# A change to a kernel

A Trainium2 kernel in raw Bass. Each change is traced through the code before it is run; then its result is given, and at the end why.

## The inputs

From the reference program:

~~~python
kernel_name = 'mk_xattn_ffn_d2_seqx_r8_8b6f01'
~~~

The reference program's inputs, by name, type and shape:

~~~text
x: float32 [4, 256, 512]
ctx_1024: float32 [4, 64, 128]
_lenS2: int32 [4]
mask_SxS2_ff0: float32 [256, 64]
L0_ffn_gate_q: int32 [1792, 512]
L0_ffn_gate_s: float32 [1792, 4]
L0_ffn_up_q: int32 [1792, 512]
L0_ffn_up_s: float32 [1792, 4]
L0_ffn_down_q: int32 [512, 1792]
L0_ffn_down_s: float32 [512, 14]
L1_xattn_L_sy: float32 [64, 64]
L1_xattn_L_gy_w: float32 [64, 128]
L1_xattn_L_gy_b: float32 [64]
L1_xattn_L_yy_w: float32 [512, 64]
L1_xattn_L_yy_b: float32 [512]
L1_xattn_L_ys: float32 [256, 512]
L1_xattn_L_ss: float32 [256, 64]
L1_xattn_L_gs_w: float32 [256, 128]
L1_xattn_L_gs_b: float32 [256]
L1_xattn_Wa_s: float32 [64, 64]
L1_xattn_Wa_h: float32 [64, 128]
L1_xattn_ba: float32 [64]
L1_xattn_conv_w: float32 [10, 1, 101]
L1_xattn_Wa_f: float32 [64, 10]
L1_xattn_va: float32 [64]
L1_ffn_gate_w: float32 [16, 512]
L1_ffn_u: float32 [896, 512]
L1_ffn_g: float32 [896, 512]
L1_ffn_d: float32 [512, 896]
~~~

## The kernel

This version passes the check below. Parts that the changes do not touch are left out, as marked.

~~~python
from contextlib import ExitStack
import numpy as np
import concourse.bass as bass
from concourse import mybir
ALU = mybir.AluOpType
ACT = mybir.ActivationFunctionType
F32 = mybir.dt.float32
F16 = mybir.dt.float16
BF16 = mybir.dt.bfloat16
I32 = mybir.dt.int32
U32 = mybir.dt.uint32
AX = mybir.AxisListType
P = 128
B, S, H = 4, 256, 512
T, D = 64, 128
NCH = 2
CL = S // NCH
KT = H // P
HEADS, HD = 32, 16
I0, IT0 = 1792, 14
NE, EI = 16, 56
I1, IT1 = NE * EI, NE * EI // P
J = 64
KW = 101
FCH = 10
TH = T // 2
NF = T
BIG = 1.0e30
EPS = 1e-5
def shape_constants():
# ... lines 31 to 49 left out
    fwd4 = np.tile(fwd.T, (B, 1))
# ... lines 51 to 53 left out
    return {
# ... lines 55 to 60 left out
        "c_iota": np.tile(np.arange(NE, dtype=f32), (P, 1)),
        "c_time": np.tile(np.arange(T, dtype=f32), (B, 1)),
        "c_time2": np.stack([np.tile(np.arange(TH), B), np.tile(np.arange(TH, T), B)]).astype(f32),
        "c_gatescale": np.stack([np.where(np.arange(P) < J, 1.0, 2.0), np.ones(P)], 1).astype(f32),
        "c_batchsel": (bm[None] == four).astype(f32),
        "c_half_batch": np.concatenate([np.repeat(np.eye(2), B, 1), np.tile(-2 * BIG * (np.arange(B)[None] != four), (1, 2))]).astype(f32),
    }
def build(nc, a, out):
    with ExitStack() as ctx:
        def sb(name, shape, dt=F32):
            return ctx.enter_context(nc.sbuf_tensor(name, shape, dt))
        def sem(name):
            return ctx.enter_context(nc.semaphore(name))
        x_sb = sb("x_sb", [P, NCH * B, H])
        xn = sb("xn", [P, 2, H])
        xT = sb("xT", [P, KT, B * CL])
# ... lines 77 to 81 left out
        krep = sb("krep", [P, KT, B, T])
        headsel = sb("headsel", [P, 8])
        kbd = sb("kbd", [P, 2, 512])
# ... lines 85 to 88 left out
        wbig = sb("wbig", [P, 2 * KT * I0 + IT0 * H])
        sscale = sb("sscale", [P, 2, I0])
        interT = sb("interT", [P, IT0, B * CL])
        tanh_sb = sb("tanh_sb", [P, 2, 512])
        act_sb = sb("act_sb", [P, 2, 512])
        otmp = act_sb[:, 0, :]
        lys = sb("lys", [P, KT, 256])
        gbias = sb("gbias", [P, 2])
        gscale = sb("gscale", [P, 2])
# ... lines 98 to 120 left out
        enc = sb("enc", [P, P])
        enc3 = sb("enc3", [P, 3, P], BF16)
        hg = sb("hg", [P, 2, 256])
        hg3 = interT[:, 7:9, :].rearrange("p a n -> p (a n)").bitcast(BF16)[:, 0:1536].rearrange("p (j h g) -> p j h g", j=3, h=2)
        hy = sb("hy", [P, 2, J])
        onesb = sb("onesb", [P, P], BF16)
        lens = sb("lens", [B, 1], I32)
# ... lines 128 to 168 left out
        reuse = sscale[:].rearrange("p a b -> p (a b)")
# ... lines 170 to 172 left out
        rin_free = rin[:].rearrange("p l b -> p (l b)").rearrange("p (g n) -> p g n", g=4)
        scores = [interT[:, 0:4, :], rin_free]
        pT = [interT[:, 4:6, :], reuse[:, 0:1024].rearrange("p (i n) -> p i n", i=2)]
        xT_tile = reuse[:, 1024:1536].rearrange("p (k t) -> p k t", k=KT)
        more = interT[:, 6:13, :].rearrange("p a n -> p (a n)").rearrange("p (i n) -> p i n", i=2)
        scales = [sscale[:, 0, :], sscale[:, 1, :], more[:, 0, :], more[:, 1, :]]
        ahist2 = ahist.rearrange("p (i two) b -> p i two b", two=2)
        shist2 = shist.rearrange("p (i two) b -> p i two b", two=2)
        rin2 = rin[:].rearrange("p (i two) b -> p i two b", two=2)
        bank = [ctx.enter_context(nc.psum_tensor(f"bank{i}", [P, 512], F32)) for i in range(8)]
        nw = KT * I0
        wg = wbig[:, 0:nw].rearrange("p (k o) -> p k o", k=KT)
        wu = wbig[:, nw:2 * nw].rearrange("p (k o) -> p k o", k=KT)
        wd = wbig[:, 2 * nw:].rearrange("p (k o) -> p k o", k=IT0)
        m1 = KT * I1
        w1g = wbig[:, 0:m1].rearrange("p (k o) -> p k o", k=KT)
        w1u = wbig[:, m1:2 * m1].rearrange("p (k o) -> p k o", k=KT)
# ... lines 190 to 193 left out
        names = """vareps_ready mv_ready rstd_ready x_in attn_in w0_in sc_in rec_in setup_in w1_in fin_in out_done
            gdeq_in ln_ready tr_done xT_ready chain pchain achain
            kbd_ready score_done score_read sub_done exp_done pt_done pt_copied av_part attn_done
            deq0 deq1 gu_done th_done inter_done down_done x_added
            rec_done rin_ready
            vbd_zero setup_v setup_mm setup_ps setup_cp setup_a mask_ready scale_ready
            pre_done th_s th_full th_lo_ready eb_done et_done mx_ready eh_ready ex_ready el_ready sum_done ah_done hg_done rinv_ready ahn_ready
# ... lines 201 to 208 left out
        SETUP = 25
        DPART = [(0, 3), (3, 6), (6, 9), (9, 12), (12, 14)]
        STEPS = 10
        def scores_of(k):
            return scores[k % 2 if k < B else 1]
        def ln_of(k):
            return k if k < B else B + k
        def attention_bank(k, kind, n):
            if k < B:
                return bank[2 * kind + n % 2]
            return bank[(k + (0, 1, 1 + KT)[kind] + (n % 4)) % 2]
        def chunk_steps(c, tile_steps):
            tiles = [tile_steps(c * B + b) for b in range(B)]
            for b in range(B):
                for j in range(STEPS):
                    if c == 0 and b > 0 and j < STEPS // 2:
                        continue
                    next(tiles[b])
                    yield
                    if c == 0 and b + 1 < B and j >= STEPS // 2:
                        next(tiles[b + 1])
                        yield
        @block.sync
        def _(sp):
            for c in range(NCH):
                sp.dma_start(x_sb[:, c * B:(c + 1) * B, :], a["x"][:, c * CL:(c + 1) * CL, :].rearrange("b p h -> p b h")).then_inc(x_in[c], 16)
                if c == 0:
                    sp.dma_start(ident[:], a["c_ident"]).then_inc(s["attn_in"], 16)
                    sp.dma_start(headsel[:], a["c_headsel"]).then_inc(s["attn_in"], 16)
                    sp.dma_start(krep[:], a["krep"]).then_inc(s["attn_in"], 16)
                    sp.dma_start(mask_sb[:], a["mask_SxS2_ff0"].rearrange("(c p) t -> p c t", p=P)).then_inc(s["attn_in"], 16)
                    sp.wait_ge(s["vbd_zero"], 1)
                    for b in range(B):
                        v = a["ctx_1024"][b].rearrange("t (g d) -> t g d", g=8)
                        for h in range(2):
                            sp.dma_start(vbd[h * T:(h + 1) * T, b, :, h * 17:h * 17 + HD], v).then_inc(s["attn_in"], 16)
            for i, (dst, src) in enumerate(((wg, a["gate_qT"]), (wu, a["up_qT"]), (wd, a["down_qT"]))):
                sp.dma_start(dst.bitcast(I32), src.rearrange("(k p) o -> p k o", p=P)).then_inc(w_in[i], 16)
            for n in range(8 + len(DPART)):
                if n >= 4:
                    sp.wait_ge(s["deq0"], n - 3)
                if n < 8:
                    src = a["gate_sT"] if n < 4 else a["up_sT"]
                    sp.dma_start(scales[n % 4], src[n % 4:n % 4 + 1, :].partition_broadcast(P)).then_inc(w_sc[n % 4], 16)
                else:
                    i0, i1 = DPART[n - 8]
                    sp.dma_start(scales[n % 4][:, 0:(i1 - i0) * H],
                                 a["down_sT"][i0:i1, :].rearrange("g h -> (g h)").unsqueeze(0).partition_broadcast(P)).then_inc(w_sc[n % 4], 16)
            sp.dma_start(lys[:], a["LysT"].rearrange("(k p) o -> p k o", p=P)).then_inc(s["rec_in"], 16)
            sp.dma_start(gbias[:], a["gsb2"]).then_inc(s["rec_in"], 16)
            sp.dma_start(gscale[:], a["c_gatescale"]).then_inc(s["rec_in"], 16)
            small_loads = [(ctxT[:], a["ctxT"]), (wahT[:], a["WahT"]), (lgsT[:], a["LgsT"]), (lgyT[:], a["LgyT"]),
                           (lssT[:], a["LssT"]), (lsyT[:], a["LsyT"]), (convw[:], a["convw"]),
                           (wafT[:], a["WafT"]), (fwd[:], a["c_fwd"]), (inv[:], a["c_inv"]), (ker[:], a["c_ker"]),
                           (lens[:], a["lens"]), (time[:], a["c_time"]), (time2[:], a["c_time2"]),
                           (bsel_f[:], a["c_batchsel"]), (etl_f[2:2 + B, :], a["c_batchsel"]), (etr_f[:], a["c_half_batch"])]
            for h in range(2):
                small_loads.append((ba2[h * J:(h + 1) * J, :], a["ba"]))
                small_loads.append((va2[h * J:(h + 1) * J, :], a["va"]))
                small_loads.append((wasT[:, h * J:(h + 1) * J], a["WasT"]))
                small_loads.append((lens2[h:h + 1, :], a["lens"].rearrange("b o -> o b")))
            assert len(small_loads) == SETUP
            for dst, src in small_loads:
                sp.dma_start(dst, src).then_inc(s["setup_in"], 16)
            for dst, src in ((bgy[:], a["bgy"]), (gwT[:], a["gwT"].rearrange("(k p) e -> p k e", p=P)), (iota[:], a["c_iota"])):
                sp.dma_start(dst, src).then_inc(s["fin_in"], 16)
            sp.wait_ge(s["down_done"], 2 * B)
            for dst, src in ((w1g, a["g1T"]), (w1u, a["u1T"]), (w1d, a["d1T"])):
                sp.dma_start(dst, src.rearrange("(k p) o -> p k o", p=P)).then_inc(s["w1_in"], 16)
            for dst, src in ((expert, a["c_expert"]), (lyy[0:J, :], a["LyyT"]), (lyy[J:J + 1, :], a["byy"])):
                sp.dma_start(dst, src).then_inc(s["w1_in"], 16)
            for k in range(NCH * B):
                c, b = divmod(k, B)
                sp.wait_ge(s["x_added"], 2 * B + 2 * B * c + B + b + 1)
                sp.dma_start(out[b, c * CL:(c + 1) * CL, :], x_sb[:, k, :]).then_inc(s["out_done"], 16)
            sp.wait_ge(s["out_done"], 16 * NCH * B)
        @block.gpsimd
        def _(pool):
            nc.gpsimd.memset(vbd[:], 0.0).then_inc(s["pchain"], 1)
            nc.gpsimd.memset(onesb[:], 1.0)
            nc.gpsimd.memset(minus_half[:], -0.5)
            pool.wait_ge(s["pchain"], 1)
            nc.gpsimd.memset(vbd[0:T, :, :, 16:17], 1.0).then_inc(s["pchain"], 1)
            pool.wait_ge(s["pchain"], 2)
            nc.gpsimd.memset(vbd[T:P, :, :, 33:34], 1.0).then_inc(s["vbd_zero"], 1)
            def rstd_of(n):
                pool.wait_ge(s["mv_ready"], n + 1)
                nc.gpsimd.tensor_scalar(vareps[:], mv[:, n % 2, 1:2], EPS, None, ALU.add).then_inc(s["vareps_ready"], 1)
                pool.wait_ge(s["vareps_ready"], n + 1)
                nc.gpsimd.tensor_tensor(rstd[:, n % 2, :], vareps[:], minus_half[:], ALU.pow).then_inc(s["rstd_ready"], 1)
            pool.wait_ge(s["attn_in"], 16 * 12)
            for k in range(NCH * B):
                b = k % B
                rstd_of(ln_of(k))
                for kt in range(KT):
                    n = k * KT + kt
                    if n >= 2:
                        pool.wait_ge(s["score_done"], n - 1)
                    nc.gpsimd.tensor_tensor(
                        kbd[:, n % 2, :].rearrange("p (h t) -> p h t", h=8),
                        krep[:, kt, b, :].unsqueeze(1).broadcast_to([P, 8, T]),
                        headsel[:].unsqueeze(2).broadcast_to([P, 8, T]), ALU.mult).then_inc(s["kbd_ready"], 1)
                if k == B - 1:
                    for j in range(B, 2 * B):
                        rstd_of(j)
            for j in range(3 * B, 6 * B):
                rstd_of(j)
            pool.wait_ge(s["setup_in"], 16 * SETUP)
            nc.gpsimd.tensor_scalar(lssT[:, 0:J], lssT[:, 0:J], 0.5, None, ALU.mult)
            nc.gpsimd.tensor_scalar(lssT[:, 2 * J:4 * J], lssT[:, 2 * J:4 * J], 0.5, None, ALU.mult)
            nc.gpsimd.tensor_scalar(lsyT[:], lsyT[:], 0.5, None, ALU.mult)
            nc.gpsimd.tensor_scalar(wasT[:], wasT[:], 0.5, None, ALU.mult)
            nc.gpsimd.tensor_scalar(lgsT[:, J:2 * J], lgsT[:, J:2 * J], 2.0, None, ALU.mult).then_inc(s["scale_ready"], 1)
            nc.gpsimd.memset(xs[:], 0.0)
            nc.gpsimd.memset(s2[:], 0.0).then_inc(s["s_ready"], 1)
            nc.gpsimd.memset(sh[:], 0.0)
            nc.gpsimd.memset(sl[:], 0.0).then_inc(s["sl_ready"], 1)
            nc.gpsimd.memset(vah[:], 0.0)
            nc.gpsimd.memset(vae[:], 0.0).then_inc(s["pchain"], 1)
            pool.wait_ge(s["deq0"], 8 + len(DPART))
            pool.wait_ge(s["pchain"], 3)
            nc.gpsimd.memset(uT[J:J + 1, :, :], 1.0).then_inc(s["pchain"], 1)
            pool.wait_ge(s["pchain"], 4)
            nc.gpsimd.tensor_copy(vah[0:J, 0, :], va2[0:J, 0:1].broadcast_to([J, TH]))
            nc.gpsimd.tensor_copy(vae[0:J, 0, :], va2[0:J, 0:1].broadcast_to([J, B])).then_inc(s["pchain"], 1)
            pool.wait_ge(s["pchain"], 5)
            nc.gpsimd.tensor_copy(vah[J:P, 1, :], va2[J:P, 0:1].broadcast_to([J, TH]))
            nc.gpsimd.tensor_copy(vae[J:P, 1, :], va2[J:P, 0:1].broadcast_to([J, B])).then_inc(s["setup_v"], 1)
            pool.wait_ge(s["setup_v"], 1)
            nc.gpsimd.tensor_copy(identb[:], ident[:]).then_inc(s["hist_done"], 4)
            with pool.Fori(0, S // 2) as i:
                for par in range(2):
                    l = i * 2 + par
                    pool.wait_ge(s["s_ready"], l + 1)
                    nc.gpsimd.tensor_copy(shist2[:, bass.ds(i, 1), par, :], s2[:, par:par + 1, :]).then_inc(s["kept"], 1)
                    pool.wait_ge(s["rinv_ready"], l + 1)
                    nc.gpsimd.tensor_tensor(ahist2[:, bass.ds(i, 1), par, :].rearrange("p one (o b) -> p (one o) b", o=2),
# ... lines 346 to 350 left out
        def _(dve):
            chain = [0]
            def link(ins):
                chain[0] += 1
                ins.then_inc(s["chain"], 1)
                dve.wait_ge(s["chain"], chain[0])
            def layernorm(n, k):
                if n >= 2:
                    dve.wait_ge(s["tr_done"], n - 1)
                q = n % 2
                link(nc.vector.bn_stats(stats[:, q, :], x_sb[:, k, :]))
                nc.vector.bn_aggr(mv[:, q, :], stats[:, q, :]).then_inc(s["mv_ready"], 1)
                dve.wait_ge(s["rstd_ready"], n + 1)
                nc.vector.tensor_scalar(xn[:, q, :], x_sb[:, k, :], mv[:, q, 0:1], rstd[:, q, 0:1],
                                        ALU.subtract, ALU.mult).then_inc(s["ln_ready"], 1)
            def dequantise(n):
                dve.wait_ge(w_in[min(n // 4, 2)], 16)
                dve.wait_ge(w_sc[n % 4], 16 * (n // 4 + 1))
                if n < 8:
                    w = (wg if n < 4 else wu)[:, n % 4, :]
                    sc_ap = scales[n % 4]
                else:
                    i0, i1 = DPART[n - 8]
                    w = wd[:, i0:i1, :].rearrange("p k o -> p (k o)")
                    sc_ap = scales[n % 4][:, 0:(i1 - i0) * H]
                nc.vector.tensor_tensor(w, w.bitcast(I32), sc_ap, ALU.mult).then_inc(s["deq0"], 1)
            def attention(k):
                c, b = divmod(k, B)
                sc = scores_of(k)
                yield
                for kt in range(KT):
                    n = k * KT + kt
                    dve.wait_ge(s["score_done"], n + 1)
                    before = k - (2 if c == 0 else 1)
                    if kt == 0 and before >= 0:
                        dve.wait_ge(s["pt_done"], 4 * (before + 1))
                    v = sc[:, kt, :].rearrange("p (h t) -> p h t", h=8)
                    link(nc.vector.scalar_tensor_tensor(
                        v, attention_bank(k, 1, n)[:].rearrange("p (h t) -> p h t", h=8), 0.25,
                        mask_sb[:, c:c + 1, :].broadcast_to([P, 8, T]), ALU.mult, ALU.add))
                    sc_max = smax[:, kt * 8:(kt + 1) * 8]
                    link(nc.vector.tensor_reduce(sc_max, v, AX.X, ALU.max))
                    nc.vector.tensor_tensor(v, v, sc_max.unsqueeze(2).broadcast_to([P, 8, T]), ALU.subtract).then_inc(s["sub_done"], 1)
                    if kt == 2 and b + 1 < B:
                        layernorm(ln_of(k + 1), k + 1)
                    yield
                for g in range(4):
                    if c == 0 and b > 0:
                        dequantise(4 * (b - 1) + g)
                    yield
                dve.wait_ge(s["av_part"], 4 * (k + 1))
                for h in range(2):
                    o = bank[6 + h][:, 0:272].rearrange("p (h e) -> p h e", e=17)
                    r = rsum[:, 16 * h:16 * h + 16]
                    link(nc.vector.reciprocal(r.unsqueeze(2), o[:, :, 16:17]))
                    link(nc.vector.tensor_tensor(otmp[:, 256 * h:256 * h + 256].rearrange("p (h d) -> p h d", d=HD), o[:, :, 0:HD],
                                                 r.unsqueeze(2).broadcast_to([P, 16, HD]), ALU.mult))
                nc.vector.tensor_tensor(x_sb[:, k, :], x_sb[:, k, :], otmp, ALU.add).then_inc(s["attn_done"], 1)
                dve.wait_ge(s["attn_done"], k + 1)
                yield
            def swiglu(base, tiles, expert_weights, other=None):
                for it in range(tiles):
                    n = base + it
                    if other is not None:
                        for _ in range(3):
                            next(other, None)
                    dve.wait_ge(s["th_done"], n + 1)
                    q = n % 2
                    link(nc.vector.scalar_tensor_tensor(act_sb[:, q, :], tanh_sb[:, q, :], 1.0, bank[2 + q][:], ALU.add, ALU.mult))
                    if expert_weights:
                        link(nc.vector.scalar_tensor_tensor(act_sb[:, q, :], act_sb[:, q, :], 0.5, bank[4 + q][:], ALU.mult, ALU.mult))
                        nc.vector.tensor_tensor(interT[:, it, :], act_sb[:, q, :], bank[q][:], ALU.mult).then_inc(s["inter_done"], 1)
                    else:
                        nc.vector.scalar_tensor_tensor(interT[:, it, :], act_sb[:, q, :], 0.5, bank[4 + q][:], ALU.mult, ALU.mult).then_inc(s["inter_done"], 1)
            added = [0]
            def add_residual(k, bk, ready, count):
                dve.wait_ge(ready, count)
                added[0] += 1
                nc.vector.tensor_tensor(x_sb[:, k, :], x_sb[:, k, :], bk[:], ALU.add).then_inc(s["x_added"], 1)
                dve.wait_ge(s["x_added"], added[0])
            dve.wait_ge(x_in[0], 16)
            layernorm(0, 0)
            for _ in chunk_steps(0, attention):
                pass
            dequantise(8 + len(DPART) - 1)
            for b in range(B):
                layernorm(B + b, b)
            dve.wait_ge(x_in[1], 16)
            layernorm(ln_of(B), B)
            swiglu(0, IT0, False, chunk_steps(1, attention))
            for b in range(B):
                add_residual(b, bank[6 + b % 2], s["down_done"], b + 1)
                layernorm(3 * B + b, b)
            for b in range(B):
                layernorm(4 * B + b, B + b)
            swiglu(IT0, IT0, False)
            for b in range(B):
                add_residual(B + b, bank[6 + b % 2], s["down_done"], B + b + 1)
                layernorm(5 * B + b, B + b)
            dve.wait_ge(s["setup_in"], 16 * SETUP)
            nc.vector.tensor_copy(lensf[:], lens[:])
# ... lines 452 to 458 left out
            nc.vector.tensor_copy(bsel[:], bsel_f[:]).then_inc(s["mask_ready"], 1)
            def in_parts(dst, src):
                for j in range(3):
                    link(nc.vector.tensor_copy(dst[:, j], src))
                    if j < 2:
                        link(nc.vector.tensor_tensor(src, src, dst[:, j], ALU.subtract))
# ... lines 465 to 472 left out
            def by_half(ap):
                return ap.rearrange("p (o b) -> p o b", o=2)
# ... lines 475 to 491 left out
                    def spread(h):
                        return nc.vector.tensor_tensor(qv[:, h, :, :], inv[:].unsqueeze(1).broadcast_to([P, B, TH]),
                                                       ahn[:, 4 * h:4 * h + 4].unsqueeze(2).broadcast_to([P, B, TH]), ALU.mult)
# ... lines 495 to 541 left out
        def _(act):
            def copy_xT(n, b):
                act.wait_ge(s["tr_done"], n + 1)
                nc.scalar.activation(xT[:, :, b * CL:(b + 1) * CL], bank[n % 2][:].rearrange("p (k t) -> p k t", k=KT), ACT.Copy).then_inc(s["xT_ready"], 1)
            def attention(k):
                c, b = divmod(k, B)
                n = ln_of(k)
                act.wait_ge(s["tr_done"], n + 1)
                if c == 1 and b > 0:
                    act.wait_ge(s["score_done"], KT * k)
                nc.scalar.activation(xT[:, :, b * CL:(b + 1) * CL] if c == 0 else xT_tile,
                                     attention_bank(k, 0, n)[:].rearrange("p (k t) -> p k t", k=KT), ACT.Copy).then_inc(s["xT_ready"], 1)
                yield
                sc = scores_of(k)
                for kt in range(KT):
                    act.wait_ge(s["sub_done"], k * KT + kt + 1)
                    nc.scalar.activation(sc[:, kt, :], sc[:, kt, :], ACT.Exp).then_inc(s["exp_done"], 1)
                    yield
                for g in range(4):
                    n = 4 * k + g
                    act.wait_ge(s["pt_done"], n + 1)
                    if n >= 2:
                        act.wait_ge(s["av_part"], n - 1)
                    nc.scalar.activation(pT[c][:, n % 2, :], attention_bank(k, 2, n)[:], ACT.Copy).then_inc(s["pt_copied"], 1)
                    yield
                yield
            def tanh_gate(base, tiles, other=None):
                for it in range(tiles):
                    n = base + it
                    if other is not None:
                        for _ in range(3):
                            next(other, None)
                    act.wait_ge(s["gu_done"], n + 1)
                    if n >= 2:
                        act.wait_ge(s["inter_done"], n - 1)
                    nc.scalar.activation(tanh_sb[:, n % 2, :], bank[2 + n % 2][:], ACT.Tanh, scale=0.5).then_inc(s["th_done"], 1)
            for _ in chunk_steps(0, attention):
                pass
            for c in range(NCH):
# ... lines 581 to 585 left out
                if c == 0:
                    act.wait_ge(s["rec_in"], 48)
                    for gp in range(2):
                        last = nc.scalar.activation(gbias[:, gp:gp + 1], gbias[:, gp:gp + 1], ACT.Copy, scale=gscale[:, gp:gp + 1])
                    last.then_inc(s["achain"], 1)
                    act.wait_ge(s["achain"], 1)
                for gp in range(2):
                    act.wait_ge(s["rec_done"], 2 * c + gp + 1)
# ... lines 594 to 639 left out
        def _(pe):
            mm = nc.tensor.matmul
            def transposes(n):
                pe.wait_ge(s["ln_ready"], n + 1)
                if n >= 2:
                    pe.wait_ge(s["xT_ready"], n - 1)
                for kt in range(KT):
                    last = nc.tensor.transpose(bank[n % 2][:, kt * P:(kt + 1) * P], xn[:, n % 2, kt * P:(kt + 1) * P], ident[:])
                last.then_inc(s["tr_done"], 1)
            def attention(k):
                c, b = divmod(k, B)
                n_ln = ln_of(k)
                pe.wait_ge(s["ln_ready"], n_ln + 1)
                if n_ln >= 2:
                    pe.wait_ge(s["xT_ready"], n_ln - 1)
                for kt in range(KT):
                    last = nc.tensor.transpose(attention_bank(k, 0, n_ln)[:, kt * P:(kt + 1) * P], xn[:, n_ln % 2, kt * P:(kt + 1) * P], ident[:])
                last.then_inc(s["tr_done"], 1)
                yield
                pe.wait_ge(s["xT_ready"], n_ln + 1)
                for kt in range(KT):
                    n = k * KT + kt
                    pe.wait_ge(s["kbd_ready"], n + 1)
                    if n >= 2:
                        pe.wait_ge(s["sub_done"], n - 1)
                    mm(attention_bank(k, 1, n)[:], xT[:, kt, b * CL:(b + 1) * CL] if c == 0 else xT_tile[:, kt, :], kbd[:, n % 2, :],
                       start=True, stop=True).then_inc(s["score_done"], 1)
                    yield
                sc = scores_of(k)
                for g in range(5):
                    if g < 4:
                        n = 4 * k + g
                        pe.wait_ge(s["exp_done"], n + 1)
                        if c == 1 and g < 2:
                            pe.wait_ge(s["sub_done"], KT * k + 3 + g)
                        if n >= 2:
                            pe.wait_ge(s["pt_copied"], n - 1)
                        for j in range(4):
                            last = nc.tensor.transpose(attention_bank(k, 2, n)[:, j * P:(j + 1) * P], sc[:, g, j * P:(j + 1) * P], ident[:])
                        last.then_inc(s["pt_done"], 1)
                    if g >= 1:
                        n = 4 * k + g - 1
                        pe.wait_ge(s["pt_copied"], n + 1)
                        if g == 1 and k > 0:
                            pe.wait_ge(s["attn_done"], k)
                        for j in range(4):
                            p = 4 * (g - 1) + j
                            last = mm(bank[6 + p // 8][:, (p % 8) * 34:(p % 8) * 34 + 34], pT[c][:, n % 2, j * P:(j + 1) * P],
                                      vbd[:, b, p // 2, :], start=True, stop=True)
                        last.then_inc(s["av_part"], 1)
                    yield
            def gate_up(base, tiles, g, u, weights, other=None):
                for it in range(tiles):
                    n = base + it
                    if n >= 2:
                        pe.wait_ge(s["inter_done"], n - 1)
                    if weights:
                        mm(bank[n % 2][:], expert[:, it * P:(it + 1) * P], wT[:], start=True, stop=True)
                    for w, bk in ((g, bank[2 + n % 2]), (u, bank[4 + n % 2])):
                        for kt in range(KT):
                            last = mm(bk[:], w[:, kt, it * P:(it + 1) * P], xT[:, kt, :], start=(kt == 0), stop=(kt == KT - 1))
                            if other is not None and (w is g and kt in (0, 3) or w is u and kt == 1):
                                next(other, None)
                    last.then_inc(s["gu_done"], 1)
            def down(base_inter, tiles, w, base_add):
                for b in range(B):
                    if b == 0:
                        pe.wait_ge(s["inter_done"], base_inter + tiles)
                    if b >= 2:
                        pe.wait_ge(s["x_added"], base_add + b - 1)
                    for it in range(tiles):
                        last = mm(bank[6 + b % 2][:], interT[:, it, b * CL:(b + 1) * CL], w[:, it, :], start=(it == 0), stop=(it == tiles - 1))
                    last.then_inc(s["down_done"], 1)
            pe.wait_ge(s["attn_in"], 16 * 12)
            for _ in chunk_steps(0, attention):
                pass
            for c in range(NCH):
                for b in range(B):
                    transposes(B + 3 * B * c + b)
                if c == 0:
                    pe.wait_ge(s["deq0"], 8 + len(DPART))
                pe.wait_ge(s["xT_ready"], 2 * B + 3 * B * c)
                gate_up(c * IT0, IT0, wg, wu, False, chunk_steps(1, attention) if c == 0 else None)
                down(c * IT0 + 0, IT0, wd, c * B)
                for b in range(B):
                    transposes((3 + 2 * c) * B + b)
                pe.wait_ge(s["xT_ready"], (4 + 2 * c) * B)
                if c == 0:
                    pe.wait_ge(s["rec_in"], 48)
                for gp in range(2):
                    for kt in range(KT):
                        last = mm(bank[4 + gp][:], lys[:, kt, gp * P:(gp + 1) * P], xT[:, kt, :], start=(kt == 0), stop=(kt == KT - 1))
                    last.then_inc(s["rec_done"], 1)
            pe.wait_ge(s["setup_in"], 16 * SETUP)
            pe.wait_ge(s["scale_ready"], 1)
            pe.wait_ge(s["setup_v"], 1)
            pe.wait_ge(s["mask_ready"], 1)
            pe.wait_ge(s["rin_ready"], 4)
            mm(bank[0][0:KW, 0:J], convw[:], wafT[:], start=True, stop=True).then_inc(s["setup_mm"], 1)
            for h in range(2):
                mm(bank[1][h * J:(h + 1) * J, 0:P], wahT[:], ctxT[:, h, :], start=True, stop=True)
# ... lines 741 to 749 left out
            def masks():
                mm(bank[2][:, 0:T], bsel[:], maskb[:], start=True, stop=False, skip_group_check=True)
                mm(bank[3][:, 0:8], etl[:], etr[:], start=True, stop=False, skip_group_check=True)
            def context_part(par):
                for j in range(3):
                    mm(bank[par][:, 0:P], identb[:], enc3[:, j, :], start=(j == 0), stop=False, skip_group_check=True)
# ... lines 756 to 782 left out
                    def gates(parts, e, first, final):
                        for gp in range(2):
                            for j in parts:
                                for h in range(2):
                                    ins = mm(bank[4][:, 4 * gp:4 * gp + 4], hg3[:, j, h, gp * P:(gp + 1) * P], e[:, 4 * h:4 * h + 4],
                                             start=(first and gp == 0 and j == 0 and h == 0), stop=final, skip_group_check=True)
                        return ins
# ... lines 790 to 838 left out
def kernel(**inputs):
# ... lines 840 to 845 left out
    krep = np.repeat(kT[:, None], 4, 1).reshape(KT, P, B, T).transpose(1, 0, 2, 3)
# ... lines 847 to 864 left out
    aps = {k[2:]: nc.dram_tensor(k, v.shape, mybir.dt.from_np(v.dtype), kind="ExternalInput").ap() for k, v in arrays.items()}
    out = nc.dram_tensor("d_out", (B, S, H), F32, kind="ExternalOutput").ap()
# ... lines 867 to 870 left out
~~~

## The check

Each version is built for the chip and then run in the instruction-level simulator with its race detector on. The run must end, and the outputs must be finite and agree with the reference within bounds. A version can fail by a data race, a semaphore race, a deadlock, NaN or inf, wrong values, a read of memory that it has not written, or a refusal by the build. The simulator fills memory that was never written with NaN and refuses most reads of bytes that still belong to an earlier tile.

## Change 1, to the kernel above

~~~diff
--- before.py
+++ after.py
@@ -20,6 +20,7 @@
 I0, IT0 = 1792, 14
 NE, EI = 16, 56
 I1, IT1 = NE * EI, NE * EI // P
+WSCALE = 256.0
 J = 64
 KW = 101
 FCH = 10
@@ -91,7 +92,6 @@
         interT = sb("interT", [P, IT0, B * CL])
         tanh_sb = sb("tanh_sb", [P, 2, 512])
         act_sb = sb("act_sb", [P, 2, 512])
-        otmp = act_sb[:, 0, :]
         lys = sb("lys", [P, KT, 256])
         gbias = sb("gbias", [P, 2])
         gscale = sb("gscale", [P, 2])
@@ -121,6 +121,7 @@
         enc = sb("enc", [P, P])
         enc3 = sb("enc3", [P, 3, P], BF16)
         hg = sb("hg", [P, 2, 256])
+        otmp = hg[:].rearrange("p h g -> p (h g)")
         hg3 = interT[:, 7:9, :].rearrange("p a n -> p (a n)").bitcast(BF16)[:, 0:1536].rearrange("p (j h g) -> p j h g", j=3, h=2)
         hy = sb("hy", [P, 2, J])
         onesb = sb("onesb", [P, P], BF16)
@@ -173,7 +174,7 @@
         rin_free = rin[:].rearrange("p l b -> p (l b)").rearrange("p (g n) -> p g n", g=4)
         scores = [interT[:, 0:4, :], rin_free]
         pT = [interT[:, 4:6, :], reuse[:, 0:1024].rearrange("p (i n) -> p i n", i=2)]
-        xT_tile = reuse[:, 1024:1536].rearrange("p (k t) -> p k t", k=KT)
+        xT_tile = [interT[:, 13, :].rearrange("p (k t) -> p k t", k=KT), reuse[:, 1024:1536].rearrange("p (k t) -> p k t", k=KT)]
         more = interT[:, 6:13, :].rearrange("p a n -> p (a n)").rearrange("p (i n) -> p i n", i=2)
         scales = [sscale[:, 0, :], sscale[:, 1, :], more[:, 0, :], more[:, 1, :]]
         ahist2 = ahist.rearrange("p (i two) b -> p i two b", two=2)
@@ -181,9 +182,13 @@
         rin2 = rin[:].rearrange("p (i two) b -> p i two b", two=2)
         bank = [ctx.enter_context(nc.psum_tensor(f"bank{i}", [P, 512], F32)) for i in range(8)]
         nw = KT * I0
-        wg = wbig[:, 0:nw].rearrange("p (k o) -> p k o", k=KT)
-        wu = wbig[:, nw:2 * nw].rearrange("p (k o) -> p k o", k=KT)
-        wd = wbig[:, 2 * nw:].rearrange("p (k o) -> p k o", k=IT0)
+        words = wbig[:].bitcast(F16).rearrange("p (n two) -> p two n", two=2)
+        def in_tiles(ap, k):
+            return ap.rearrange("p (k o) -> p k o", k=k)
+        wg, wu, wd = [[in_tiles(words[:, part, lo:hi], k) for part in (1, 0)]
+                      for lo, hi, k in ((0, nw, KT), (nw, 2 * nw, KT), (2 * nw, 2 * nw + IT0 * H, IT0))]
+        x_part = [in_tiles(xT[:].rearrange("p k t -> p (k t)").bitcast(F16)[:, i * KT * B * CL:(i + 1) * KT * B * CL], KT) for i in range(2)]
+        i_part = [in_tiles(interT[:].rearrange("p k t -> p (k t)").bitcast(F16)[:, i * IT0 * B * CL:(i + 1) * IT0 * B * CL], IT0) for i in range(2)]
         m1 = KT * I1
         w1g = wbig[:, 0:m1].rearrange("p (k o) -> p k o", k=KT)
         w1u = wbig[:, m1:2 * m1].rearrange("p (k o) -> p k o", k=KT)
@@ -194,7 +199,7 @@
         names = """vareps_ready mv_ready rstd_ready x_in attn_in w0_in sc_in rec_in setup_in w1_in fin_in out_done
             gdeq_in ln_ready tr_done xT_ready chain pchain achain
             kbd_ready score_done score_read sub_done exp_done pt_done pt_copied av_part attn_done
-            deq0 deq1 gu_done th_done inter_done down_done x_added
+            product_ready high_ready low_ready low_odd xl_ready act_ready ih_ready gu_done th_done inter_done down_done x_added
             rec_done rin_ready
             vbd_zero setup_v setup_mm setup_ps setup_cp setup_a mask_ready scale_ready
             pre_done th_s th_full th_lo_ready eb_done et_done mx_ready eh_ready ex_ready el_ready sum_done ah_done hg_done rinv_ready ahn_ready
@@ -209,6 +214,17 @@
         SETUP = 25
         DPART = [(0, 3), (3, 6), (6, 9), (9, 12), (12, 14)]
         STEPS = 10
+        def weight_slice(n):
+            if n < 8:
+                lo, size = n * I0, I0
+            else:
+                i0, i1 = DPART[n - 8]
+                lo, size = 2 * nw + i0 * H, (i1 - i0) * H
+            return (scales[n % 4][:, 0:size], wbig[:, lo:lo + size].bitcast(I32), words[:, 1, lo:lo + size], words[:, 0, lo:lo + size])
+        def slices_at(k, g):
+            if k == 0:
+                return [0] if g == 3 else []
+            return [4 * k - 3 + g] if k < B and g < 4 else []
         def scores_of(k):
             return scores[k % 2 if k < B else 1]
         def ln_of(k):
@@ -242,11 +258,12 @@
                         v = a["ctx_1024"][b].rearrange("t (g d) -> t g d", g=8)
                         for h in range(2):
                             sp.dma_start(vbd[h * T:(h + 1) * T, b, :, h * 17:h * 17 + HD], v).then_inc(s["attn_in"], 16)
-            for i, (dst, src) in enumerate(((wg, a["gate_qT"]), (wu, a["up_qT"]), (wd, a["down_qT"]))):
+            for i, (dst, src) in enumerate(((in_tiles(wbig[:, 0:nw], KT), a["gate_qT"]), (in_tiles(wbig[:, nw:2 * nw], KT), a["up_qT"]),
+                                            (in_tiles(wbig[:, 2 * nw:], IT0), a["down_qT"]))):
                 sp.dma_start(dst.bitcast(I32), src.rearrange("(k p) o -> p k o", p=P)).then_inc(w_in[i], 16)
             for n in range(8 + len(DPART)):
                 if n >= 4:
-                    sp.wait_ge(s["deq0"], n - 3)
+                    sp.wait_ge(s["low_odd" if n % 2 else "low_ready"], n // 2 - 1)
                 if n < 8:
                     src = a["gate_sT"] if n < 4 else a["up_sT"]
                     sp.dma_start(scales[n % 4], src[n % 4:n % 4 + 1, :].partition_broadcast(P)).then_inc(w_sc[n % 4], 16)
@@ -297,21 +314,53 @@
                 pool.wait_ge(s["vareps_ready"], n + 1)
                 nc.gpsimd.tensor_tensor(rstd[:, n % 2, :], vareps[:], minus_half[:], ALU.pow).then_inc(s["rstd_ready"], 1)
             pool.wait_ge(s["attn_in"], 16 * 12)
-            for k in range(NCH * B):
-                b = k % B
-                rstd_of(ln_of(k))
+            def low_part(n):
+                product, _, high, low = weight_slice(n)
+                pool.wait_ge(s["high_ready"], n + 1)
+                nc.gpsimd.tensor_tensor(low, product, high, ALU.subtract).then_inc(s["low_ready"], 1)
+            def key_block(k, kt):
+                n = k * KT + kt
+                if n >= 2:
+                    pool.wait_ge(s["score_done"], n - 1)
+                nc.gpsimd.tensor_tensor(
+                    kbd[:, n % 2, :].rearrange("p (h t) -> p h t", h=8),
+                    krep[:, kt, k % B, :].unsqueeze(1).broadcast_to([P, 8, T]),
+                    headsel[:].unsqueeze(2).broadcast_to([P, 8, T]), ALU.mult).then_inc(s["kbd_ready"], 1)
+            def attention(k):
+                key_block(k, 0)
+                key_block(k, 1)
+                yield
                 for kt in range(KT):
-                    n = k * KT + kt
-                    if n >= 2:
-                        pool.wait_ge(s["score_done"], n - 1)
-                    nc.gpsimd.tensor_tensor(
-                        kbd[:, n % 2, :].rearrange("p (h t) -> p h t", h=8),
-                        krep[:, kt, b, :].unsqueeze(1).broadcast_to([P, 8, T]),
-                        headsel[:].unsqueeze(2).broadcast_to([P, 8, T]), ALU.mult).then_inc(s["kbd_ready"], 1)
-                if k == B - 1:
-                    for j in range(B, 2 * B):
-                        rstd_of(j)
-            for j in range(3 * B, 6 * B):
+                    if kt + 2 < KT:
+                        key_block(k, kt + 2)
+                    if kt == 2 and k % B + 1 < B:
+                        rstd_of(ln_of(k + 1))
+                    yield
+                for g in range(4):
+                    for n in slices_at(k, g):
+                        if n % 2 == 0:
+                            low_part(n)
+                    yield
+                yield
+            rstd_of(0)
+            for _ in chunk_steps(0, attention):
+                pass
+            for j in range(B, 2 * B):
+                rstd_of(j)
+            def hidden_low(base, other=None):
+                for it in range(IT0):
+                    n = base + it
+                    if other is not None:
+                        for _ in range(6 if it == 0 else 3):
+                            next(other, None)
+                    pool.wait_ge(s["ih_ready"], n + 1)
+                    nc.gpsimd.tensor_tensor(i_part[1][:, it, :], act_sb[:, n % 2, :], i_part[0][:, it, :], ALU.subtract).then_inc(s["inter_done"], 1)
+            rstd_of(2 * B)
+            hidden_low(0, chunk_steps(1, attention))
+            for j in range(3 * B, 5 * B):
+                rstd_of(j)
+            hidden_low(IT0)
+            for j in range(5 * B, 6 * B):
                 rstd_of(j)
             pool.wait_ge(s["setup_in"], 16 * SETUP)
             nc.gpsimd.tensor_scalar(lssT[:, 0:J], lssT[:, 0:J], 0.5, None, ALU.mult)
@@ -325,7 +374,6 @@
             nc.gpsimd.memset(sl[:], 0.0).then_inc(s["sl_ready"], 1)
             nc.gpsimd.memset(vah[:], 0.0)
             nc.gpsimd.memset(vae[:], 0.0).then_inc(s["pchain"], 1)
-            pool.wait_ge(s["deq0"], 8 + len(DPART))
             pool.wait_ge(s["pchain"], 3)
             nc.gpsimd.memset(uT[J:J + 1, :, :], 1.0).then_inc(s["pchain"], 1)
             pool.wait_ge(s["pchain"], 4)
@@ -364,16 +412,18 @@
                 nc.vector.tensor_scalar(xn[:, q, :], x_sb[:, k, :], mv[:, q, 0:1], rstd[:, q, 0:1],
                                         ALU.subtract, ALU.mult).then_inc(s["ln_ready"], 1)
             def dequantise(n):
+                product, integers, _, _ = weight_slice(n)
                 dve.wait_ge(w_in[min(n // 4, 2)], 16)
                 dve.wait_ge(w_sc[n % 4], 16 * (n // 4 + 1))
-                if n < 8:
-                    w = (wg if n < 4 else wu)[:, n % 4, :]
-                    sc_ap = scales[n % 4]
-                else:
-                    i0, i1 = DPART[n - 8]
-                    w = wd[:, i0:i1, :].rearrange("p k o -> p (k o)")
-                    sc_ap = scales[n % 4][:, 0:(i1 - i0) * H]
-                nc.vector.tensor_tensor(w, w.bitcast(I32), sc_ap, ALU.mult).then_inc(s["deq0"], 1)
+                nc.vector.scalar_tensor_tensor(product, integers, WSCALE, product, ALU.mult, ALU.mult).then_inc(s["product_ready"], 1)
+            def low_part(n):
+                product, _, high, low = weight_slice(n)
+                dve.wait_ge(s["high_ready"], n + 1)
+                nc.vector.tensor_tensor(low, product, high, ALU.subtract).then_inc(s["low_odd"], 1)
+            def input_low(n, b):
+                dve.wait_ge(s["xT_ready"], n + 1)
+                nc.vector.tensor_tensor(x_part[1][:, :, b * CL:(b + 1) * CL], bank[n % 2][:].rearrange("p (k t) -> p k t", k=KT),
+                                        x_part[0][:, :, b * CL:(b + 1) * CL], ALU.subtract).then_inc(s["xl_ready"], 1)
             def attention(k):
                 c, b = divmod(k, B)
                 sc = scores_of(k)
@@ -395,8 +445,10 @@
                         layernorm(ln_of(k + 1), k + 1)
                     yield
                 for g in range(4):
-                    if c == 0 and b > 0:
-                        dequantise(4 * (b - 1) + g)
+                    for n in slices_at(k, g):
+                        dequantise(n)
+                        if n >= 2 and n % 2 == 0:
+                            low_part(n - 1)
                     yield
                 dve.wait_ge(s["av_part"], 4 * (k + 1))
                 for h in range(2):
@@ -416,36 +468,44 @@
                             next(other, None)
                     dve.wait_ge(s["th_done"], n + 1)
                     q = n % 2
+                    if n >= 2:
+                        dve.wait_ge(s["inter_done"], n - 1)
                     link(nc.vector.scalar_tensor_tensor(act_sb[:, q, :], tanh_sb[:, q, :], 1.0, bank[2 + q][:], ALU.add, ALU.mult))
                     if expert_weights:
                         link(nc.vector.scalar_tensor_tensor(act_sb[:, q, :], act_sb[:, q, :], 0.5, bank[4 + q][:], ALU.mult, ALU.mult))
                         nc.vector.tensor_tensor(interT[:, it, :], act_sb[:, q, :], bank[q][:], ALU.mult).then_inc(s["inter_done"], 1)
                     else:
-                        nc.vector.scalar_tensor_tensor(interT[:, it, :], act_sb[:, q, :], 0.5, bank[4 + q][:], ALU.mult, ALU.mult).then_inc(s["inter_done"], 1)
+                        nc.vector.scalar_tensor_tensor(act_sb[:, q, :], act_sb[:, q, :], 0.5 / WSCALE ** 2, bank[4 + q][:],
+                                                       ALU.mult, ALU.mult).then_inc(s["act_ready"], 1)
             added = [0]
-            def add_residual(k, bk, ready, count):
+            def add_residual(k, bk, ready, count, scale=1.0):
                 dve.wait_ge(ready, count)
                 added[0] += 1
-                nc.vector.tensor_tensor(x_sb[:, k, :], x_sb[:, k, :], bk[:], ALU.add).then_inc(s["x_added"], 1)
+                nc.vector.scalar_tensor_tensor(x_sb[:, k, :], bk[:], scale, x_sb[:, k, :], ALU.mult, ALU.add).then_inc(s["x_added"], 1)
                 dve.wait_ge(s["x_added"], added[0])
             dve.wait_ge(x_in[0], 16)
             layernorm(0, 0)
             for _ in chunk_steps(0, attention):
                 pass
-            dequantise(8 + len(DPART) - 1)
             for b in range(B):
                 layernorm(B + b, b)
+                if b > 0:
+                    input_low(B + b - 1, b - 1)
+            input_low(2 * B - 1, B - 1)
             dve.wait_ge(x_in[1], 16)
             layernorm(ln_of(B), B)
             swiglu(0, IT0, False, chunk_steps(1, attention))
             for b in range(B):
-                add_residual(b, bank[6 + b % 2], s["down_done"], b + 1)
+                add_residual(b, bank[6 + b % 2], s["down_done"], b + 1, 1 / WSCALE)
                 layernorm(3 * B + b, b)
             for b in range(B):
                 layernorm(4 * B + b, B + b)
+                if b > 0:
+                    input_low(4 * B + b - 1, b - 1)
+            input_low(5 * B - 1, B - 1)
             swiglu(IT0, IT0, False)
             for b in range(B):
-                add_residual(B + b, bank[6 + b % 2], s["down_done"], B + b + 1)
+                add_residual(B + b, bank[6 + b % 2], s["down_done"], B + b + 1, 1 / WSCALE)
                 layernorm(5 * B + b, B + b)
             dve.wait_ge(s["setup_in"], 16 * SETUP)
             nc.vector.tensor_copy(lensf[:], lens[:])
@@ -542,14 +602,15 @@
         def _(act):
             def copy_xT(n, b):
                 act.wait_ge(s["tr_done"], n + 1)
-                nc.scalar.activation(xT[:, :, b * CL:(b + 1) * CL], bank[n % 2][:].rearrange("p (k t) -> p k t", k=KT), ACT.Copy).then_inc(s["xT_ready"], 1)
+                dst = x_part[0] if n // B in (1, 4) else xT
+                nc.scalar.activation(dst[:, :, b * CL:(b + 1) * CL], bank[n % 2][:].rearrange("p (k t) -> p k t", k=KT), ACT.Copy).then_inc(s["xT_ready"], 1)
             def attention(k):
                 c, b = divmod(k, B)
                 n = ln_of(k)
                 act.wait_ge(s["tr_done"], n + 1)
-                if c == 1 and b > 0:
+                if b > 0:
                     act.wait_ge(s["score_done"], KT * k)
-                nc.scalar.activation(xT[:, :, b * CL:(b + 1) * CL] if c == 0 else xT_tile,
+                nc.scalar.activation(xT_tile[c],
                                      attention_bank(k, 0, n)[:].rearrange("p (k t) -> p k t", k=KT), ACT.Copy).then_inc(s["xT_ready"], 1)
                 yield
                 sc = scores_of(k)
@@ -563,9 +624,17 @@
                     if n >= 2:
                         act.wait_ge(s["av_part"], n - 1)
                     nc.scalar.activation(pT[c][:, n % 2, :], attention_bank(k, 2, n)[:], ACT.Copy).then_inc(s["pt_copied"], 1)
+                    for n in slices_at(k, g):
+                        product, _, high, _ = weight_slice(n)
+                        act.wait_ge(s["product_ready"], n + 1)
+                        nc.scalar.activation(high, product, ACT.Copy).then_inc(s["high_ready"], 1)
                     yield
                 yield
+            def hidden_high(n, it):
+                act.wait_ge(s["act_ready"], n + 1)
+                nc.scalar.activation(i_part[0][:, it, :], act_sb[:, n % 2, :], ACT.Copy).then_inc(s["ih_ready"], 1)
             def tanh_gate(base, tiles, other=None):
+                first = tiles == IT0
                 for it in range(tiles):
                     n = base + it
                     if other is not None:
@@ -573,8 +642,13 @@
                             next(other, None)
                     act.wait_ge(s["gu_done"], n + 1)
                     if n >= 2:
-                        act.wait_ge(s["inter_done"], n - 1)
-                    nc.scalar.activation(tanh_sb[:, n % 2, :], bank[2 + n % 2][:], ACT.Tanh, scale=0.5).then_inc(s["th_done"], 1)
+                        act.wait_ge(s["act_ready"] if n < 2 * IT0 else s["inter_done"], n - 1)
+                    nc.scalar.activation(tanh_sb[:, n % 2, :], bank[2 + n % 2][:], ACT.Tanh,
+                                         scale=0.5 / WSCALE if first else 0.5).then_inc(s["th_done"], 1)
+                    if first and it > 0:
+                        hidden_high(n - 1, it - 1)
+                if first:
+                    hidden_high(base + tiles - 1, tiles - 1)
             for _ in chunk_steps(0, attention):
                 pass
             for c in range(NCH):
@@ -662,7 +736,7 @@
                     pe.wait_ge(s["kbd_ready"], n + 1)
                     if n >= 2:
                         pe.wait_ge(s["sub_done"], n - 1)
-                    mm(attention_bank(k, 1, n)[:], xT[:, kt, b * CL:(b + 1) * CL] if c == 0 else xT_tile[:, kt, :], kbd[:, n % 2, :],
+                    mm(attention_bank(k, 1, n)[:], xT_tile[c][:, kt, :], kbd[:, n % 2, :],
                        start=True, stop=True).then_inc(s["score_done"], 1)
                     yield
                 sc = scores_of(k)
@@ -688,7 +762,31 @@
                                       vbd[:, b, p // 2, :], start=True, stop=True)
                         last.then_inc(s["av_part"], 1)
                     yield
-            def gate_up(base, tiles, g, u, weights, other=None):
+            def first_gate_up(base, other=None):
+                for it in range(IT0):
+                    n = base + it
+                    if n >= 2:
+                        pe.wait_ge(s["act_ready"], n - 1)
+                    for w, bk in ((wg, bank[2 + n % 2]), (wu, bank[4 + n % 2])):
+                        for kt in range(KT):
+                            for wi, xi in ((0, 0), (1, 0), (0, 1)):
+                                last = mm(bk[:], w[wi][:, kt, it * P:(it + 1) * P], x_part[xi][:, kt, :],
+                                          start=(kt == 0 and wi + xi == 0), stop=(kt == KT - 1 and xi == 1))
+                            if other is not None and (w is wg and kt in (0, 3) or w is wu and kt == 1):
+                                next(other, None)
+                    last.then_inc(s["gu_done"], 1)
+            def first_down(c):
+                for b in range(B):
+                    if b == 0:
+                        pe.wait_ge(s["inter_done"], (c + 1) * IT0)
+                    if b >= 2:
+                        pe.wait_ge(s["x_added"], c * B + b - 1)
+                    for it in range(IT0):
+                        for ii, wi in ((0, 0), (0, 1), (1, 0)):
+                            last = mm(bank[6 + b % 2][:], i_part[ii][:, it, b * CL:(b + 1) * CL], wd[wi][:, it, :],
+                                      start=(it == 0 and ii + wi == 0), stop=(it == IT0 - 1 and ii == 1))
+                    last.then_inc(s["down_done"], 1)
+            def gate_up(base, tiles, g, u, weights):
                 for it in range(tiles):
                     n = base + it
                     if n >= 2:
@@ -698,8 +796,6 @@
                     for w, bk in ((g, bank[2 + n % 2]), (u, bank[4 + n % 2])):
                         for kt in range(KT):
                             last = mm(bk[:], w[:, kt, it * P:(it + 1) * P], xT[:, kt, :], start=(kt == 0), stop=(kt == KT - 1))
-                            if other is not None and (w is g and kt in (0, 3) or w is u and kt == 1):
-                                next(other, None)
                     last.then_inc(s["gu_done"], 1)
             def down(base_inter, tiles, w, base_add):
                 for b in range(B):
@@ -715,12 +811,18 @@
                 pass
             for c in range(NCH):
                 for b in range(B):
+                    if b >= 2:
+                        pe.wait_ge(s["xl_ready"], B * c + b - 1)
                     transposes(B + 3 * B * c + b)
                 if c == 0:
-                    pe.wait_ge(s["deq0"], 8 + len(DPART))
-                pe.wait_ge(s["xT_ready"], 2 * B + 3 * B * c)
-                gate_up(c * IT0, IT0, wg, wu, False, chunk_steps(1, attention) if c == 0 else None)
-                down(c * IT0 + 0, IT0, wd, c * B)
+                    pe.wait_ge(s["low_ready"], 4)
+                    pe.wait_ge(s["low_odd"], 4)
+                pe.wait_ge(s["xl_ready"], B * (c + 1))
+                first_gate_up(c * IT0, chunk_steps(1, attention) if c == 0 else None)
+                if c == 0:
+                    pe.wait_ge(s["low_ready"], 7)
+                    pe.wait_ge(s["low_odd"], 6)
+                first_down(c)
                 for b in range(B):
                     transposes((3 + 2 * c) * B + b)
                 pe.wait_ge(s["xT_ready"], (4 + 2 * c) * B)
~~~

### Trace

1. The hunks in order.
   - Constant `WSCALE`.
   - `otmp` moves from `act_sb` to `hg` (512 F32 words).
   - `xT_tile` becomes a pair: `interT` row 13 and `reuse[1024:1536]`.
   - `words` is `wbig` as F16, split into two interleaved halves. `wg, wu, wd` become [high, low] pairs. `x_part` and `i_part` are F16 halves of `xT` and `interT`.
   - `deq0` gives way to `product_ready`, `high_ready`, `low_ready`, `low_odd`, `xl_ready`, `act_ready`, `ih_ready`.
   - `weight_slice` and `slices_at` are added. The sync queue's scale loads wait on the low semaphores.
   - Pool: generator attention, even `low_part`, `hidden_low`.
   - Vector: product, odd `low_part`, `input_low`, scaled swiglu and residual.
   - Scalar: high parts, `x_part` copies, `hidden_high`.
   - PE: three-product gate/up and down, with new waits.

2. Slices. `slices_at` gives k=0: 0; k=1: 1,2,3,4; k=2: 5..8; k=3: 9..12, which is 13 in all. Even lows 0,2,..,12 make `low_ready` 7. Odd lows come from `if n >= 2 and n % 2 == 0: low_part(n - 1)`, so 1,3,..,11 make `low_odd` 6. PE waits for 4 and 4 (slices 0..7), then 7 and 6. The totals meet the waits exactly.

3. Scale slots. The load of n waits for count `n // 2 - 1`. n=4: `low_ready` 1 (slice 0). n=5: `low_odd` 1 (slice 1). n=7: `low_odd` 2 (1,3). n=12: `low_ready` 5 (0,2,4,6,8). Each is the low of n-4, the last reader of that slot, and it waited on `high_ready`, so the scalar read is finished too.

4. Bytes of `wbig`. The product goes to the scale slot. The high write waits `product_ready` n+1, so the integers have been read. Low goes to `words[:, 0]`, high to `words[:, 1]`, and `for part in (1, 0)` names them high, low. Offsets: n=4 gives 4*1792 = nw, the start of `wu`; n=8 gives 2*nw. Widths 7168+7168+7168 = 21504 words fill `wbig`. F16 operands with step 2 start on 2-byte multiples, which the Trainium skill's SBUF page allows.

5. Can the slice chain deadlock in chunk 0? Every generator has ten steps: Pool 1+4+4+1, vector and scalar the same, PE 1+4+5. Vector at n=2 (k=1, g=1) wants `high_ready` 2, given by scalar at g=0 from product 1, already issued. Dequantise 5 wants low 1, done at n=2. Pool at tile k step 5+g waits for scalar at that step. That needs PE transposes of g, preceded by tile k+1 step g-1, whose key blocks Pool has already issued. No cycle.

6. Key blocks. Step 0 issues n=4k and 4k+1, waiting `score_done` 4k-1 and 4k. Step 1 issues 4k+2, waiting 4k+1, from PE step 1. The rstd for the next tile sits at kt==2 in both Pool and vector. Overall the rstd order 0-3, 4-7, 8, 9-11, 12-19, 20-23 equals the layernorm order, and 16-19 come before `hidden_low(IT0)`, as vector needs.

7. `xT_tile[0]` is one buffer. Tile k's copy now waits `score_done` 4k whenever b>0, meaning all scores of k-1 are complete. Row 13 is outside `scores[0]` (0:4), `pT[0]` (4:6) and `more` (6:13).

8. `input_low` reads `bank[n % 2]` late. n=4 reads bank 0; transposes(6) writes bank 0 and waits `xl_ready` 1. n=5 and transposes(7): 2. Banks 0 and 1 are next used after PE's `xl_ready` 4. For c=1 the first guard is 4+2-1 = 5. Vector runs layernorm 4, 5, then input_low(4); layernorm(6) needs `tr_done` 5, so no wait is circular. Scalar and vector do not meet on a bank because `xT_ready` n+1 separates them. `n // B in (1, 4)` picks 4..7 and 16..19; 12..15 and 20..23 stay F32. The scalar lines calling these copies are partly left out.

9. `xT` reuse: copy 16 overwrites words read by the rec matmuls. It waits `tr_done` 17, after them on PE, whose page states matmuls complete in program order. Banks 4/5 in c=1 are covered because `xl_ready` 8 follows `xT_ready` 20, behind scalar's earlier rec reads.

10. `hidden_low` and chunk 1 attention. Pool has run 6+3it steps before waiting `ih_ready` it+1. Scalar gives that at iteration it+1, after 3(it+2) = 6+3it steps. it=0: 6 and 6; it=6: 24 and 24; it=11: 39 and 39; Pool passes 40 at it=12. Last, `hidden_high(base + tiles - 1, ...)` serves it=13. PE needs no key block past those steps. Vector at n=2 waits `inter_done` 1, whose chain needs only vector it=0 and PE it=1. It closes.

11. `act_sb[:, q, :]` now has three users. Vector rewrites it at n after `inter_done` n-1, Pool's finish on n-2; Pool had `ih_ready`, so scalar is also finished. `tanh_sb` and banks 2..5 are released by `act_ready` n-1, raised by the final vector reader. Was `otmp` in `act_sb` a hazard? The move to `hg` closes that; the printed early phase has no other user of `hg`.

12. `i_part` over old contents. `i_part[0]` is rows 0..6, `i_part[1]` rows 7..13, overlapping slots 2 and 3. Pool's lows all precede `rstd_of(4)`; layernorm(8) needs `rstd_ready` 9, and PE's attention follows it, so a write to `pT[1]` or `xT_tile[1]` follows those reads. The first `i_part[0]` and `i_part[1]` writes wait `act_ready` 1. Vector issues that after layernorm(8), which had `rstd_ready` 9, and after its own low_part(11). Slice 12 covers 0:1024 of slot 0, and slice 8's low was awaited by load 12.

13. Down: `inter_done` 14 implies both parts and, through vector step 39 at it=13, the last read of banks 6/7. c=1 writes of `i_part` follow `gu_done` 15, after `first_down(0)`. Expert n=28 waits 27 of Pool's 28; vector increments only after `down_done`, so increments stay ordered.

14. Numbers. Gate and up carry 256 each: tanh uses 0.5/256, hidden 0.5/65536, residual 1/256. The products hi·hi, lo·hi, hi·lo omit only lo·lo, near 2^-22. Start and stop flags fall on the first and last product. Input scales are partly left out (kernel), but 256 times ordinary weights is far inside F16 range.

15. The removed `deq0` wait before the `uT` memset: Pool has by then passed the rstd waits 0-23 and all `hidden_low` waits, later than every slice.

16. Weighing: no fault was found. The riskiest new access is `input_low` reading the transpose bank after scalar's copy. `pe.wait_ge(s["xl_ready"], B * c + b - 1)` closes it. The forecast is a pass, with residual doubt on the hidden aliases and the range.

Verdict before the run: it passes the check (chance of passing: 88 in 100).

### Result

The version passed the check.

## Why change 1 passed

A near version deadlocked:

~~~text
DeadlockException: Deadlock detected!
simulate(): machine quiescent with 24 timeline(s) still parked — deadlock:
  core 0 I-124: parked on SemWait { wait: SyncWait { sync_type: semaphore, id: 138, ant_name: Some("s_down_done"), wait_mode: sem_ge_imm, wait_value: Some(8), wait_reg: None }, receive_overhead_ns: 0 }
  core 0 I-1800: parked on SemWait { wait: SyncWait { sync_type: semaphore, id: 122, ant_name: Some("s_sub_done"), wait_mode: sem_ge_imm, wait_value: Some(20), wait_reg: None }, receive_overhead_ns: 8 }
[cut]
~~~

From that version to this one:

~~~diff
--- before.py
+++ after.py
@@ -352,5 +352,5 @@
                     n = base + it
                     if other is not None:
-                        for _ in range(3):
+                        for _ in range(6 if it == 0 else 3):
                             next(other, None)
                     pool.wait_ge(s["ih_ready"], n + 1)
~~~

The easiest break is the step count between Pool and the other engines in chunk 1. `ih_ready` 1 comes from scalar's `hidden_high(n - 1, it - 1)` at it=1, after six attention steps. Among these, the exp of tile 4, kt=3, waits for `sub_done` 4*4+3+1 = 20.

Vector raises 20 in its fifth step. Its fourth step, kt=2, raises 19 and then runs `layernorm(ln_of(k + 1), k + 1)`, which is layernorm(9) and waits for `rstd_ready` 10. Pool issues `rstd_of(9)` in its fourth step.

With `for _ in range(3)` Pool took only three steps (key blocks 0 and 1, then 2, then 3) and then waited for `ih_ready` 1. The ring is Pool on scalar, scalar on vector, vector on Pool. The message shows a wait for `s_sub_done` at 20. It names no engine: scalar's exp is likely, but PE's wait at g=1 has the same value. The wait on `s_down_done` 8 is the sync queue's and is downstream.

`for _ in range(6 if it == 0 else 3)` lets Pool issue `rstd_of(9)` first, and keeps it at 6+3it steps, equal to scalar's 3(it+2). The rule comes from the code: an engine's wait blocks everything queued behind it.

On a chip. No chip run of this version is shown, and a pass in the simulator leaves that open.

The trace in hindsight. The forecast was right. Step 10 decided it: it counted 6+3it against 3(it+2), which is the property the near version lacked. It did not name the `rstd_of(9)` dependency that makes the count matter.

One claim in step 10 is false: "whose chain needs only vector it=0 and PE it=1". `inter_done` 1 needs `ih_ready` 1, which scalar queues after the exp waiting for `sub_done` 20. Vector raises that in its it=1 steps, after layernorm(9), which needs Pool's fourth step.

Step 16 ranked `input_low` as the riskiest access; the near run points to the step count. Steps 8 and 14 rested partly on left-out lines (the scalar copy calls, the input scales). The pass settles the doubts on aliases and F16 range for the simulator's inputs only.

To carry over. When a generator is interleaved with per-tile waits on several engines, count how many steps each engine has issued before each blocking wait. List everything the awaited engine needs from the blocked engine's later steps, including side calls such as the next tile's `rstd_of`.
